# A change to a kernel

A Trainium2 kernel in raw Bass. Each change is traced through the code before it is run; then its result is given, and at the end why.

## The inputs

From the reference program:

~~~python
kernel_name = 'mk_flamingo_gated_d4_seqx_r8_8a6472'
~~~

The reference program's inputs, by name, type and shape:

~~~text
x: float32 [4, 512, 128]
ctx_1024: float32 [4, 77, 128]
mask_BxSxS2_bk0: bool [4, 512, 77]
mask_Bx1x1xS2_bf1: bool [4, 1, 1, 77]
g_xattn: float32 [4]
g_ffn: float32 [4]
L0_xattn_Wq: float32 [128, 128]
L0_xattn_bq: float32 [128]
L0_xattn_Wk: float32 [128, 128]
L0_xattn_bk: float32 [128]
L0_xattn_Wv: float32 [128, 128]
L0_xattn_bv: float32 [128]
L0_xattn_Wo: float32 [128, 128]
L0_xattn_bo: float32 [128]
L0_ffn_router_w: float32 [128, 8]
L0_ffn_router_b: float32 [8]
L0_ffn_expert_w: float32 [8, 128, 128]
L0_ffn_expert_b: float32 [8, 128]
L1_xattn_Wq: float32 [128, 128]
L1_xattn_Wk: float32 [128, 128]
L1_xattn_Wv: float32 [128, 128]
L1_xattn_gq: float32 [128]
L1_xattn_bq: float32 [128]
L1_xattn_gk: float32 [128]
L1_xattn_bk: float32 [128]
L1_xattn_gv: float32 [128]
L1_xattn_bv: float32 [128]
L1_ffn_gate_w: float32 [8, 128]
L1_ffn_wg: float32 [8, 512, 128]
L1_ffn_bg: float32 [8, 512]
L1_ffn_wi: float32 [8, 512, 128]
L1_ffn_bi: float32 [8, 512]
L1_ffn_wo: float32 [8, 128, 512]
L1_ffn_bo: float32 [8, 128]
L2_xattn_Wq: float32 [128, 1024]
L2_xattn_bq: float32 [1024]
L2_xattn_Wk: float32 [128, 1024]
L2_xattn_bk: float32 [1024]
L2_xattn_Wv: float32 [128, 1024]
L2_xattn_bv: float32 [1024]
L2_xattn_Wo: float32 [1024, 128]
L2_xattn_bo: float32 [128]
L2_ffn_g1: float32 [128]
L2_ffn_Wq: float32 [128, 128]
L2_ffn_Wdkv: float32 [128, 64]
L2_ffn_Wuk: float32 [64, 128]
L2_ffn_Wuv: float32 [64, 128]
L2_ffn_Wo: float32 [128, 128]
L2_ffn_g2: float32 [128]
L2_ffn_gate_w: float32 [128, 8]
L2_ffn_w1: float32 [8, 128, 256]
L2_ffn_w2: float32 [8, 256, 128]
L3_xattn_w_q: float32 [128, 128]
L3_xattn_b_q: float32 [128]
L3_xattn_w_k: float32 [128, 128]
L3_xattn_b_k: float32 [128]
L3_xattn_w_v: float32 [128, 128]
L3_xattn_b_v: float32 [128]
L3_xattn_w_o: float32 [128, 128]
L3_xattn_b_o: float32 [128]
L3_ffn_Wp1: float32 [128, 128]
L3_ffn_bp1: float32 [128]
L3_ffn_Wp2: float32 [128, 8]
L3_ffn_bp2: float32 [8]
L3_ffn_W1: float32 [8, 128, 256]
L3_ffn_b1: float32 [8, 256]
L3_ffn_W2: float32 [8, 256, 128]
L3_ffn_b2: float32 [8, 128]
L3_ffn_Wo: float32 [128, 128]
L3_ffn_bo: float32 [128]
~~~

## The kernel

This version passes the check below. Parts that the changes do not touch are left out, as marked.

~~~python
import numpy as np
import concourse.bass as bass
from concourse import mybir
from contextlib import ExitStack
F32 = mybir.dt.float32
BF16 = mybir.dt.bfloat16
F16 = mybir.dt.float16
I32 = mybir.dt.int32
U8 = mybir.dt.uint8
ALU = mybir.AluOpType
ACT = mybir.ActivationFunctionType
AX = mybir.AxisListType
B, S, D = 4, 512, 128
# ... lines 14 to 16 left out
P = 128
TB = S // P
# ... lines 19 to 31 left out
HALF = 4
# ... lines 33 to 35 left out
SEL = HID2 + J2 + J2 * D + 1
# ... lines 37 to 49 left out
X0, F0, X1, F1, X2, MLA, MOE, X3, F3 = range(9)
KV1 = 2
ROUNDS = {X0: 1, F0: 1, X1: 2, F1: 1, X2: 1, MLA: 2, MOE: 1, X3: 1, F3: 1}
TURNED = {X0: 1, F0: 1, X1: 2, F1: 1, X2: 1, MLA: 1, MOE: 0, X3: 1, F3: 1}
def before(table, s, kv):
    return sum(B * table[i] for i in range(s)) + (kv if s > X1 else 0)
ROUND0 = {s: before(ROUNDS, s, KV1) + (KV1 if s == X1 else 0) for s in range(9)}
TURN0 = {s: before(TURNED, s, 1) + (1 if s == X1 else 0) + (B - 1 if s == X0 else 0) for s in range(9)}
X_NEW = {X0: NT, F0: NT, X1: NT, F1: 2 * B, X2: NT, MLA: B, MOE: NT * E, X3: NT, F3: B}
XNEW0 = {s: 2 + sum(X_NEW[i] for i in range(s)) for s in range(10)}
LAYER = {X0: 0, X1: 1, X2: 2, X3: 3}
KV_PS0 = {X0: 0, X1: 2, X2: 3, X3: 3 + H}
KV_SB0 = {X0: 0, X3: 3}
FOLD = {X0: 0, X3: 1}
KEYED = {X0: 0, X1: 1, X3: 2}
SHARES = [(h, r, min(KEYS, r + P - (h * KEYS + r) % P)) for h in range(H)
          for r in (0, P - h * KEYS % P) if r < KEYS]
E0_LINKS = NT * (HALF - 1)
WARM = {MLA: 8, F3: 6}
FOLDS = 3 * H
BY_DVE = FOLDS // 3
EARLY = 3
HALVES = 2 * B
PARTS = 5
# ... lines 74 to 79 stand in the diff
RINGS = 3
HOLD = 4
SIGNS = 96
STACK = PIECES * PIECES * HD
# ... lines 84 to 86 left out
HELD = ((0, 0), (0, 1), (1, 1), (1, 2), (2, 3))
VWIDE = 2 * len(HELD) + 1
VCOLS = TB * VROW + 2 * (16 - VE)
def extra(k):
    for name, every, offset, first, count in (("keys", 16, -20, 1, B), ("queries", 16, -18, 1, B), ("values", 16, -6, 0, B),
                                              ("turn", 4, -3, 0, QUADS), ("out", 8, 15, 0, UNITS),
# ... lines 93 to 132 left out
class Chain:
    def __init__(self, eng, sem, base=0):
        self.eng, self.sem, self.base, self.k = eng, sem, base, 0
    def link(self, ins):
        self.k += 1
        ins.then_inc(self.sem, 1)
        self.eng.wait_ge(self.sem, self.base + self.k)
GROUPS = {
    "a": [("ident", P), ("hm", H), ("hg", H // RG), ("hk", len(HELD)), ("desc", E), ("gates", 8), ("ctxT", CK),
          ("0wq", D), ("0wk", D), ("0wv", D), ("0wo", D), ("0b", 3), ("0bo", D)],
    "k": [("1wq", D), ("1wkv", 2 * D), ("1gb", 4), ("1gv", 2 * D)],
# ... lines 144 to 148 left out
    "e": [("3wq", D), ("3wk", D), ("3wv", D), ("3wo", D), ("3b", 3), ("3bo", D), ("rot", P),
# ... lines 150 to 161 left out
def build(nc, x_in, packed, w_ffn1, w_moe, w_mla, split2, w_ffn3, rope, mask1, mask3, normed1, sums1, out):
    ctx = ExitStack()
    with ctx:
# ... lines 165 to 169 left out
        def w(name, rows=P):
            a, n = PLACE[name]
            return W[0:rows, a:a + n]
        x = sb("x", [P, NT, D])
        FT = sb("FT", [P, B * S])
# ... lines 175 to 180 left out
        VW = sb("VW", [P, B, NC, D])
        VBD = sb("VBD", [P, HK])
        att = sb("att", [P, 4, HK])
        PT = sb("PT", [P, 2, NC, P])
        C = sb("C", [P, B * HK])
        U = sb("U", [P, E * EXPERT])
# ... lines 187 to 223 left out
        xT_at = (xnT_s[:, :], q1_s[:, :])
# ... lines 225 to 229 left out
        cosT = U[:, 11264:11264 + S]
        sinT = U[:, 11264 + S:11264 + 2 * S]
# ... lines 232 to 240 left out
        xn3_at = (xn_s, PT[:, 1, 4:8, :], VW[:, B - 1, 0:4, :], VW[:, B - 1, 4:8, :])
# ... lines 242 to 266 left out
        rope_a, rope_b = PT[:, 0, 4:8, :].rearrange("p c n -> p (c n)"), PT[:, 1, 0:4, :].rearrange("p c n -> p (c n)")
# ... lines 268 to 309 left out
        ps = ctx.enter_context(nc.psum_tensor("ps", [P, 8, BANK], F32))
# ... lines 311 to 316 left out
        s_stats, s_aggr, s_ve, s_rstd, s_xn = map(sem, ("stats_done", "aggregated", "var_eps", "rstd_done", "normed"))
        turned, turned_sb = sem("turned"), sem("turned_copied")
# ... lines 319 to 323 left out
        q_ps, q_sb = sem("q_ps"), sem("q_sb")
        side_ps, side_sb, offset_set = sem("side_ps"), sem("side_sb"), sem("offset_set")
        rot_ps, roped = sem("rot_ps"), sem("roped")
        y_set, tables_set, scratch = sem("y_set"), sem("tables_set"), sem("scratch")
        kv_ps, kv_sb, kv_chain = sem("kv_ps"), sem("kv_sb"), sem("kv_chain")
        kbd, vbd, vw_ps, vw_sb, vw_bo = map(sem, ("kbd_done", "vbd_done", "vw_ps", "vw_sb", "vw_bo"))
# ... lines 330 to 343 left out
        e0_ps, e0_scaled, e0_added, e0_pair, e0_half, dve_chain = map(
            sem, ("e0_ps", "e0_scaled", "e0_added", "e0_pair", "e0_half", "dve_chain"))
# ... lines 346 to 365 left out
        def wait(eng, sm, value):
            if isinstance(value, int) and value <= 0:
                return
            eng.wait_ge(sm, value)
# ... lines 370 to 375 left out
        def cols(b, n=S):
            return bass.ds(b * n, n)
# ... lines 378 to 491 left out
        def _(pe):
            mm = pe.matmul
            ident = w("ident")
# ... lines 495 to 499 left out
            def turn(nth, rounds, s=None, b=0, bank=7):
                pe.wait_ge(s_xn, TB * rounds)
                two = s is not None and turn_bank(s, 1) != 7
                pe.wait_ge(turned_sb, nth if two else nth + 1)
# ... lines 504 to 508 left out
                t.then_inc(turned, 1)
            def prepare(s, after):
                starts(pe, s)
                ahead = 1 if turn_bank(s, 1) != 7 else 0
                if s in WARM:
                    pe.wait_ge(turned_sb, TURN0[s] + 1)
                    keep_warm(WARM[s])
                for b in range(B + ahead):
                    if b < B:
                        if b == 0 and ahead:
                            pe.wait_ge(turned_sb, TURN0[s] + 1)
# ... lines 520 to 522 left out
            def turned_copied(s, b):
                pe.wait_ge(turned_sb, TURN0[s] + b + 2)
# ... lines 525 to 530 left out
            def turn_weights(n):
                pe.wait_ge(w_ready, n + 1)
                pe.transpose(ps[:, 2, 0:P], w_all[:, :, :].rearrange("p t e -> p (t e)"), ident).then_inc(wT_ps, 1)
# ... lines 534 to 539 left out
            def fold_values(s, wo, b):
                n = FOLD[s] * B + b
                pe.wait_ge(vbd, n + 1)
                pe.wait_ge(vw_sb, n + (3 if s == X0 else 1))
# ... lines 544 to 550 left out
            def keys_values(s, part=None):
                if s in (X0, X3):
# ... lines 553 to 561 left out
                    if part == 2:
                        pe.wait_ge(kv_sb, KV_SB0[s] + 1)
                        mm(ps[:, 2, 0:CK], w("rot"), k3_s, start=True, stop=True).then_inc(kv_ps, 1)
                elif s == X1:
# ... lines 566 to 570 left out
                    mm(ps[:, 0, 0:D], minus_half[:, 0:1].to_broadcast([P, P]), w("1wq"), start=True, stop=True).then_inc(kv_ps, 1)
                else:
# ... lines 573 to 586 left out
                    for b in range(B):
                        if b >= 2:
                            pe.wait_ge(fold_act, FOLDS - BY_DVE + b - 1)
                        for c in range(NC):
                            m = P if c < NC - 1 else LAST
                            k = 3 * (b % 2) + c // 4
                            t = pe.transpose(ps[0:m, k, (c % 4) * D:(c % 4 + 1) * D], VWT[:, b, c * P:c * P + m],
                                             ident)
                        t.then_inc(fold_ps, 1)
            def cross(s):
# ... lines 597 to 617 left out
                def turn_probs(t):
                    pe.wait_ge(probs, t.n + n0 + 3)
                    if isinstance(t.n, int) and t.n == 0 and s in FOLD:
                        pe.wait_ge(vw_sb, (FOLD[s] + 1) * B + 1)
                    if s == X1 and t.n == 0:
                        pe.wait_ge(turned_sb, TURN0[X1] + 2 * B + 1)
                    for k in range(3):
# ... lines 625 to 627 left out
                        for c in range(4 * k, min(4 * k + 4, NC)):
                            m = P if c < NC - 1 else LAST
                            q = pe.transpose(ps[0:m, (3 if s == X2 else 4) + k, (c % 4) * P:(c % 4 + 1) * P],
                                             att[:, 2 + t.slot(2), c * P:c * P + m], ident)
# ... lines 632 to 656 left out
            def head_values():
                pe.wait_ge(extra_read, read("route", B - 1))
                pe.wait_ge(tables_set, 6)
                pe.wait_ge(kv_chain, 5)
                for j, (a, m) in enumerate(PART):
                    for b in range(B):
                        t = mm(ps[0:m, (3, 6, 7)[j], b * P:(b + 1) * P], ctx3[:, b, :, :].rearrange("p i k -> p (i k)")[:, a % 231:a % 231 + m],
                               w("3wv"), start=True, stop=True)
                    t.then_inc(vw_ps, 1)
                for b in range(B):
                    for j, (a, m) in enumerate(PART):
                        at = (3 * b + j) * 32
                        mm(ps[0:m, 2, at:at + 32], seen3[:, b, :, :].rearrange("p i k -> p (i k)")[:, a % 231:a % 231 + m],
                           even[:, :], start=True, stop=True)
                to = ps[:, 2, 3 * P:4 * P]
                mm(to, w("3b")[:, 2:3].to_broadcast([P, P]), w("3wo"), start=True, stop=False)
                mm(to, ident, w("3bo"), start=False, stop=True).then_inc(vw_ps, 1)
            def headwise(s, wo):
                n0, m0 = tiles_before(s), 0
                def score(t):
                    pe.wait_ge(shifted, n0 + t + 1)
                    if t % TB == 0:
                        pe.wait_ge(roped, t // TB + 1)
                    for g in range(RG):
                        rows = slice(32 * g, 32 * g + 32)
                        m = mm(ps[:, g, 0:GK], FT[rows, t * P:(t + 1) * P], KBG[rows, t // TB, :], start=True, stop=True)
# ... lines 683 to 686 left out
                def turn_exp(t, parts):
                    pe.wait_ge(expd, n0 + t + 3)
                    for j in parts:
                        a, m = PART[j]
                        pe.wait_ge(probsT, 3 * (n0 + t) + j + 1)
                        for g in range(RG):
                            q = pe.transpose(ps[0:m, 4 + j, g * P:(g + 1) * P],
                                             att[:, 2 + t % 2, g * GK + a:g * GK + a + m], ident)
                        q.then_inc(probsT_ps, 1)
                def weigh(t):
                    wait(pe, cross_taken, m0 + t)
# ... lines 698 to 704 left out
                                   start=False, stop=(j == 2))
                    q.then_inc(attn_out, 1)
                pe.wait_ge(kbd, KEYED[s] + 1)
                for k in range(NT + 3):
# ... lines 709 to 714 stand in the diff
                    if 0 <= k - 3 < NT:
                        output(k - 3)
                    if 0 <= k - 2 < NT:
                        turn_exp(k - 2, (1, 2))
# ... lines 719 to 724 stand in the diff
                x0 = XNEW0[MOE]
                def up(c, u):
                    e, j = divmod(u, J2)
                    pe.wait_ge(silu, c * units + UNIT0 + u - 1)
                    mm(ps[:, u % 2, :], W1M[:, e, j * P:(j + 1) * P], FT[:, cols(c)], start=True, stop=True)\
                        .then_inc(up_ps, 1)
                def down(c, u):
                    e, j = divmod(u, J2)
                    pe.wait_ge(silu, c * units + UNIT0 + u + 1)
# ... lines 734 to 739 left out
                for c in range(B):
                    pe.wait_ge(extra_read, read("rows", c))
                    up(c, 0)
                    for u in range(1, units):
                        up(c, u)
                        down(c, u - 1)
                        if c == 0 and u == 1:
                            keys_values(X3, 2)
                        if c == 0 and u == 2:
                            beside("route", B - 2)
                        if c == 0 and u == 4:
# ... lines 751 to 759 stand in the diff
                for u in us:
                    if u >= 6:
                        pe.wait_ge(ctx_sb, u - 5)
                    c = u // 2
# ... lines 764 to 784 left out
            def routed():
                def turn_rows(j):
# ... lines 787 to 791 left out
                    pe.transpose(ps[:, j % 2, 0:P], picked[:, j % RING, 0:D], ident).then_inc(got_ps, 1)
# ... lines 793 to 826 left out
            def turn_half(h):
                pe.wait_ge(s_xn, 2 * h + 2)
                pe.wait_ge(side_sb, side_turn(h))
                for i in range(2):
                    t = pe.transpose(half_of(h)[:, i * P:(i + 1) * P], xn_s[:, 2 * (h % 2) + i, :], ident)
                t.then_inc(side_ps, 1)
            def query_half(h):
                pe.wait_ge(side_sb, side_query(h))
                mm(half_of(h), w("0wq"), xnT_s[:, h % 2 * 2 * P:(h % 2 + 1) * 2 * P], start=True, stop=True).then_inc(side_ps, 1)
            def fold_piece(p):
                b = 2 + p // PARTS
                pe.wait_ge(vbd, b + 1)
                for i in range(2):
# ... lines 840 to 843 left out
                    if c == 0:
                        t = mm(to, ident, w("0bo"), start=False, stop=True)
# ... lines 846 to 871 left out
            turn(TURN0[X0], ROUND0[X0] + 1, s=X0, b=0)
            turned_copied(X0, 0)
            mm(ps[:, 6, :], w("0wq"), xnT_s[:, :], start=True, stop=True).then_inc(q_ps, 1)
# ... lines 875 to 877 left out
            def experts0(t):
                wait(pe, e0_scaled, t - 1)
                wait(pe, e0_added, t - 1)
# ... lines 881 to 884 left out
            pe.wait_ge(turned_sb, TURN0[F0] + B + 1)
            def turn_context():
                pe.wait_ge(s_xn, TB * (ROUND0[X1] - KV1 + 1))
                for i in range(TB):
                    t = pe.transpose(ps[:, 4, i * KEYS:(i + 1) * KEYS], kv_rows[0][:, i, :], ident[0:KEYS, 0:KEYS])
                t.then_inc(turned, 1)
            pe.wait_ge(consts, 2)
            for t in range(NT):
# ... lines 893 to 899 left out
                elif t == 2:
                    pe.wait_ge(turned_sb, TURN0[X1] + 1)
                    weighted_bias(0)
            def turn_x(b):
                pe.wait_ge(x_new, XNEW0[F0] + TB * (b + 1))
                pe.wait_ge(wb_added, B)
                pe.wait_ge(turned_sb, TURN0[X1] + b)
                for i in range(TB):
                    t = pe.transpose(ps[:, 5 - b % 2, i * P:(i + 1) * P], x[:, b * TB + i, :], ident)
                t.then_inc(turned, 1)
            def q1(b):
# ... lines 911 to 914 left out
                t.then_inc(q_ps, 1)
            def turn_q1(b):
                pe.wait_ge(s_xn, TB * (ROUND0[X1] + 2 * (b + 1)))
                pe.wait_ge(turned_sb, TURN0[X1] + B + b)
                for i in range(TB):
                    t = pe.transpose(ps[:, 5 - b % 2, i * P:(i + 1) * P], xn_at[(TURN0[X1] + B + b) % 2][:, i, :], ident)
                t.then_inc(turned, 1)
# ... lines 922 to 941 left out
            def latents(b):
                turned_copied(MLA, b)
                wait(pe, mla_sb, b)
                mm(ps[0:LAT, 6, :], w("mwd"), FT[:, cols(b)], start=True, stop=True).then_inc(mla_ps, 1)
                if b == 0:
                    pe.wait_ge(ld["moe"], 32)
                    mm(ps[:, 4, :], w_q, FT[:, cols(0)], start=True, stop=True).then_inc(first_ps, 1)
                elif b == 1:
                    mm(ps[:, 5, :], w_uk, c_s[0:LAT, cols(0)], start=True, stop=True).then_inc(first_ps, 1)
# ... lines 951 to 954 left out
            def beside(name, n):
# ... lines 956 to 962 left out
                if name == "keys":
                    t = mm(bank, w_uk, c_s[0:LAT, cols(n)], start=True, stop=True)
                elif name == "queries":
                    t = mm(bank, w_q, FT[:, cols(n)], start=True, stop=True)
# ... lines 967 to 974 left out
                elif name == "out":
                    pe.wait_ge(oT_sb, n + 1)
                    for i in range(TB):
                        t = pe.transpose(bank[:, block_of(i)], oT[:, block_of(i)], ident)
                elif name == "rows":
                    pe.wait_ge(s_xn, TB * (ROUND0[MOE] + n + 1))
                    for i in range(TB):
                        t = pe.transpose(bank[:, block_of(i)], xn_at[n % 2][:, i, :], ident)
                elif name == "route":
                    for i in range(TB):
                        at = n * S + i * P
                        t = mm(bank[:, i * E:(i + 1) * E], FT[:, at:at + P], w("mgw"), start=True, stop=True)
                elif name == "mix":
                    for i in range(TB):
                        t = pe.transpose(bank[:, block_of(i)], o_s[:, n * TB + i, :], ident)
# ... lines 990 to 993 left out
            def score(step, way):
# ... lines 995 to 998 left out
                wait(pe, qk_max, t - RINGS + 1)
                mm(ps[:, 2 * (t % RINGS), 0:(i + 1) * P], queries[0:STACK, n % HOLD, g, i * P:(i + 1) * P],
                   keys[0:STACK, n % HOLD, g, 0:(i + 1) * P], start=True, stop=True).then_inc(qk_ps, 1)
            def score_by_key(step, j):
# ... lines 1003 to 1006 left out
                wait(pe, kq_exp, t - RINGS + 1)
# ... lines 1008 to 1010 left out
            def weigh(n, j):
                u, m = divmod(n, 2)
                b, c = divmod(u, 2)
                if j == 0:
                    if n % 4 == 0:
                        pe.wait_ge(extra_read, read("values", b))
                    if m == 0:
                        wait(pe, oT_sb, u)
# ... lines 1019 to 1026 left out
            for k in STEPS:
# ... lines 1028 to 1042 left out
                if k == 16 * B + 7:
                    keys_values(X3, 0)
                if ahead:
                    score(k + LEAD, 3)
                if now:
# ... lines 1048 to 1082 stand in the diff
            mm(ps[:, 6, 0:B], w("wp1"), FT[:, S - 1:B * S:S], start=True, stop=True).then_inc(pol, 1)
            pe.wait_ge(pol_sb, 1)
            for b in range(B):
                t = mm(ps[:, 7, b * E:(b + 1) * E], hp_s[:, b:b + 1].to_broadcast([P, P]), w("wp2"),
# ... lines 1087 to 1089 left out
            def up3(t):
                pe.wait_ge(sel_done, t.n + 1)
                for f in range(J2):
                    mm(ps[:, 4 * t.slot(2) + f, :], sel[:, t.slot(2), f * P:(f + 1) * P], FT[:, cols(t.n)],
                       start=True, stop=True).then_inc(h3_ps, 1)
            def down3(t):
                wait(pe, r3_sb, t.n)
# ... lines 1097 to 1110 left out
        def _(act):
            go = act.activation
            ident = w("ident")
            act.wait_ge(ld["a"], 16)
            go(tg[:, :], w("gates"), ACT.Tanh).then_inc(tanh_done, 1)
            def turned_copy(s, b, k, copies):
                act.wait_ge(turned, TURN0[s] + k * B + b + 2)
                for dst, scale, bias in copies:
                    if bias is not None:
                        t = go(dst, ps[:, turn_bank(s, b), :], ACT.Identity, scale=scale, bias=bias)
# ... lines 1121 to 1124 left out
                t.then_inc(turned_sb, 1)
# ... lines 1126 to 1131 left out
            def fold_values(s, b):
                n = b + FOLD[s] * B
                act.wait_ge(vw_ps, n + (5 if s == X0 else 3))
                copy_vw(b, fold_bank(s, b)).then_inc(vw_sb, 1)
            def keys_values(s, part=None):
                if s in (X0, X3):
# ... lines 1138 to 1141 left out
                    if part in (0, None):
                        act.wait_ge(kv_ps, KV_PS0[s] + 1)
                        go(k_to, ps[:, k0, 0:CK], ACT.Identity, bias=b_[:, 1:2]).then_inc(kv_sb, 1)
                    if part in (1, None):
                        act.wait_ge(kv_ps, KV_PS0[s] + 2)
                        go(vT_s, ps[:, k0 + 1, 0:CK], ACT.Identity, bias=b_[:, 2:3]).then_inc(kv_sb, 1)
# ... lines 1148 to 1161 left out
            def cross(s, scale):
                n0 = tiles_before(s)
                k0 = 3 if s == X2 else 4
                def stage(t):
                    act.wait_ge(scores, t.n + n0 + 1)
                    q = FT[:, bass.ds(t.n * P, P)]
# ... lines 1168 to 1171 left out
                def exponent(t):
                    if s == X1:
                        act.wait_ge(rowmax, t.n + n0 + 1)
                        act.wait_ge(probsT_ps, t.n * 3 + 3 * n0 + 3)
                        wait(act, recip, t.n + n0 - 1)
                        for h in range(SPLIT, H):
                            keys = slice(h * KEYS, (h + 1) * KEYS)
                            go(att[:, 2 + t.slot(2), keys], att[:, t.slot(2), keys], ACT.Exp,
                               bias=mx[:, t.slot(2), h:h + 1], accum_out=rs[:, t.slot(2), h:h + 1])
# ... lines 1181 to 1197 left out
                def last_queries(t):
                    if isinstance(t.n, int) and t.n == 1:
                        queries1(B - 1)
                        act.wait_ge(turned_sb, TURN0[X1] + 2 * B + 1)
# ... lines 1202 to 1210 left out
            def head_values(n):
                act.wait_ge(vbd, B + 1)
                if n == VWIDE - 1:
                    act.wait_ge(vw_ps, 10)
                    go(bias_h, ps[:, 2, 3 * P:4 * P], ACT.Copy, scale=tg[:, 3:4]).then_inc(vw_sb, 1)
                    return
                (j, i), pair = HELD[n % len(HELD)], n % len(HELD)
                m, mine = PART[j][1], slice(i * HD, (i + 1) * HD)
                if n < len(HELD):
                    act.wait_ge(vw_ps, 7 + j)
                    go(VH[0:m, :, j, :, mine], ps[0:m, (3, 6, 7)[j], :].rearrange("p (b g r) -> p b g r", b=B, g=RG)[:, :, :, mine],
                       ACT.Copy, scale=w("hk", m)[:, pair:pair + 1]).then_inc(vw_sb, 1)
                else:
# ... lines 1224 to 1229 stand in the diff
                    act.wait_ge(shifted, n0 + t + 2)
                    act.wait_ge(probsT_ps, 3 * (n0 + t) + 3)
                    go(att[:, 2 + t % 2, :], att[:, t % 2, :], ACT.Exp, scale=scale).then_inc(expd, 1)
                def take(t):
# ... lines 1234 to 1243 left out
                        go(PH[0:m, RG * j:RG * (j + 1), :].rearrange("p c n -> p (c n)"), ps[0:m, 4 + j, :], ACT.Copy)\
                            .then_inc(probsT, 1)
                for k in range(NT + 3):
                    if k == 2:
# ... lines 1248 to 1253 stand in the diff
                        take(k - 3)
                    if 0 <= k - 2 < NT:
                        copy_turned(k - 2, (1, 2))
            def gate_exp(n, chain, src, dst):
# ... lines 1258 to 1262 left out
            def hidden():
                units = E * J2
                for c in range(B):
                    for u in range(units):
                        act.wait_ge(up_ps, c * units + UNIT0 + u + 1)
                        act.wait_ge(down_ps, c * units + UNIT0 + u + 1)
                        go(hh[:, u % 2, :], ps[:, u % 2, :], ACT.Silu).then_inc(silu, 1)
                        if c == 0 and u == 4:
# ... lines 1271 to 1278 stand in the diff
            def routed():
                def rows(j):
                    act.wait_ge(got_ps, j + 1)
                    if j >= 2:
                        act.wait_ge(gi_ps, 2 * (j - 1))
                    go(pickedT[:, j % 2, :], ps[:, j % 2, 0:P], ACT.Copy).then_inc(got_sb, 1)
                def swish(j):
# ... lines 1286 to 1288 left out
                    for c in range(J1):
# ... lines 1290 to 1292 left out
                        go(sg1[:, k, c * P:(c + 1) * P], ps[:, 2 + 2 * k, c * P:(c + 1) * P], ACT.Silu,
                           bias=chosen1[:, k, at:at + 1]).then_inc(silu1, 1)
# ... lines 1295 to 1311 left out
            def normed_half(h):
                if h == 2:
                    act.wait_ge(offset_set, 2)
                for i in range(2):
                    k = 2 * h + i
                    go(xn_s[:, 2 * (h % 2) + i, :], x[:, k, :], ACT.Identity, scale=rstd[:, k:k + 1],
                       bias=offset[:, k:k + 1]).then_inc(s_xn, 1)
# ... lines 1319 to 1321 left out
            def queries_half(h):
                act.wait_ge(side_ps, side_query(h) + 1)
                go(FT[:, 2 * h * P:2 * (h + 1) * P], half_of(h), ACT.Identity, bias=w("0b")[:, 0:1]).then_inc(side_sb, 1)
# ... lines 1325 to 1363 left out
            act.wait_ge(q_ps, B)
            go(FT[:, cols(0)], ps[:, 6, :], ACT.Identity, bias=w("0b")[:, 0:1]).then_inc(q_sb, 1)
            act.wait_ge(q_sb, B)
            first_cross()
            starts(act, F0)
            for b in range(B):
                turned_copy(F0, b, 0, [(FT[:, cols(b)], None, None)])
                go(VW[:, b, :, :], ident.unsqueeze(1).to_broadcast([P, NC, D]), ACT.Copy, scale=0.0).then_inc(zeros_set, 1)
            gate_exp(0, 3, G[:, 1, :, :], G[:, 2, :, :])
            def scale0(t):
                act.wait_ge(e0_ps, t + 1)
                wait(act, e0_pair, t - 1)
                wait(act, e0_half, t - 1)
# ... lines 1377 to 1380 left out
            def context1():
                act.wait_ge(turned, TURN0[X1] + 1)
                go(kT_s, ps[:, 4, 0:CK], ACT.Identity, scale=w("1gb")[:, 2:3], bias=w("1gb")[:, 3:4])\
                    .then_inc(turned_sb, 1)
# ... lines 1385 to 1392 left out
            def turned_x(b):
                act.wait_ge(turned, TURN0[X1] + b + 2)
                if b >= 2:
                    act.wait_ge(q_ps, B + b - 1)
                go(xT_at[b % 2], ps[:, 5 - b % 2, :], ACT.Copy).then_inc(turned_sb, 1)
            def queries1(b):
                act.wait_ge(turned, TURN0[X1] + B + b + 2)
                go(FT[:, cols(b)], ps[:, 5 - b % 2, :], ACT.Identity, scale=w("1gb")[:, 0:1],
                   bias=w("1gb")[:, 1:2]).then_inc(turned_sb, 1)
            def normed_q1(b):
                nth = TURN0[X1] + B + b
                act.wait_ge(offset_set, 2 * b + 4)
                act.wait_ge(turned, nth)
                for i in range(TB):
                    k = b * TB + i
                    go(xn_at[nth % 2][:, i, :], ps[:, Q1_BANK[b], i * D:(i + 1) * D], ACT.Identity,
                       scale=rstd[:, k:k + 1], bias=offset[:, k:k + 1]).then_inc(s_xn, 2)
# ... lines 1410 to 1413 left out
            act.wait_ge(turned_sb, TURN0[X1] + B + 2)
# ... lines 1415 to 1422 left out
            act.wait_ge(turned_sb, TURN0[X1] + B + 4)
            second_cross()
            starts(act, F1)
            for b in range(B):
                turned_copy(F1, b, 0, [(FT[:, cols(b)], None, None)])
            def take_projected(us):
                for u in us:
                    c = u // 2
                    act.wait_ge(kv_ps, KV_PS0[X2] + u + 1)
                    go((kT2, vT2)[u % 2][c], ps[:, u % 6, 0:CK], ACT.Identity,
                       bias=w("2b")[:, 8 + 8 * (u % 2) + c:9 + 8 * (u % 2) + c]).then_inc(ctx_sb, 1)
# ... lines 1434 to 1445 left out
            for b in range(B):
                turned_copy(X2, b, 0, [(FT[:, cols(b)], None, None)])
            act.wait_ge(turned_sb, TURN0[X2] + B + 1)
# ... lines 1449 to 1451 left out
            for b in range(B):
                turned_copy(MLA, b, 0, [(FT[:, cols(b)], w("mg")[:, 0:1], None)])
                act.wait_ge(mla_ps, b + 1)
                go(c_s[0:LAT, cols(b)], ps[0:LAT, 6, :], ACT.Copy).then_inc(mla_sb, 1)
# ... lines 1456 to 1462 left out
            def beside(name, n):
# ... lines 1464 to 1486 left out
                elif name == "turn":
                    wait(act, neg_set, n)
                    t = go(negT[SIGNS:SIGNS + PIECES * WAYS, :], ps[SIGNS:SIGNS + PIECES * WAYS, 7, :], ACT.Copy)
                elif name == "rows":
                    t = go(FT[:, cols(n)], bank, ACT.Copy, scale=w("mg")[:, 1:2])
# ... lines 1492 to 1494 left out
            def exponent(step, j):
                n, g = divmod(step, WAYS)
                t = WAYS * step + j
                if g == 0 and j == 0:
                    wait(act, pv_ps, n - 1)
# ... lines 1500 to 1502 left out
            for k in STEPS:
                if k >= 13 and (k - 13) % 8 == 0 and (k - 13) // 8 < UNITS:
# ... lines 1505 to 1518 left out
                if k == 60:
                    gate_exp_moe(0)
                if k == 16 * B + 7:
# ... lines 1522 to 1543 stand in the diff
            for b in range(B):
                turned_copy(F3, b, 0, [(FT[:, cols(b)], None, None)])
            act.wait_ge(pol, 1)
            go(hp_s[:, :], ps[:, 6, 0:B], ACT.Gelu, bias=w("bp1")).then_inc(pol_sb, 1)
            def gelu3(t):
                sl = t.slot(2)
                wait(act, r3_ps, t.n - 1)
                for f in range(J2):
                    act.wait_ge(h3_ps, t.n * J2 + f + 1)
                    go(hh3[:, sl, f, :], ps[:, 4 * sl + f, :], ACT.Gelu, bias=sel[:, sl, HID2 + f:HID2 + f + 1])\
                        .then_inc(h3_sb, 1)
            def result3(t):
                act.wait_ge(r3_ps, t.n + 1)
                wait(act, o3_ps, t.n)
                go(r_s[:, :, :].rearrange("p i d -> p (i d)"), ps[:, 2, :], ACT.Identity,
                   bias=sel[:, t.slot(2), SEL - 1:SEL]).then_inc(r3_sb, 1)
            skewed_loop(act, [(result3, 1), (gelu3, 0)], B, 2)
        @block.gpsimd
        def _(pool):
# ... lines 1563 to 1588 left out
            def headwise(s):
                m0 = 0
                pool.wait_ge(vw_sb, VWIDE + 5)
                pool.wait_ge(s_xn, TB * (ROUND0[s] + B))
# ... lines 1593 to 1605 left out
            pool.wait_ge(s_xn, TB)
# ... lines 1607 to 1632 left out
            pool.wait_ge(s_xn, TB * ROUND0[X1])
# ... lines 1634 to 1687 left out
            def split(side, b, ops):
                rest, pieces, chain, flat_set = ((k_rest, k_pieces, k_chain, k_flat), (q_rest, q_pieces, q_chain, q_flat))[side]
                done, spilled = ((k_split, k_spilled), (q_split, q_spilled))[side]
                for op in ops:
                    if op == 0:
                        pool.wait_ge(flat_set, b + 1)
                        wait(pool, spilled, 16 * b)
# ... lines 1695 to 1733 left out
            def spread(n):
                wait(pool, diag_set, WAYS * n - 2)
# ... lines 1736 to 1778 left out
        def _(dve):
# ... lines 1780 to 1800 left out
            def normed(n, n_turn, src, dst, b, rms=None, rows=P, rounds=1):
                dve.wait_ge(s_rstd, n + 1)
                if n_turn is not None:
                    wait(dve, turned, n_turn)
                for i in range(TB):
                    k = b * TB + i
                    if rms is not None:
                        ts(dst(i), src(i), rms[0:rows, k:k + 1], None, ALU.mult).then_inc(s_xn, 1)
                    else:
                        ts(dst(i), src(i), mv[0:rows, k, 0:1], rstd[0:rows, k:k + 1], ALU.subtract, ALU.mult)\
                            .then_inc(s_xn, rounds)
# ... lines 1812 to 1820 left out
            def norm_x(s, first=0):
                moments_of_x(s, first)
                for b in range(B):
# ... lines 1824 to 1826 left out
                    else:
                        normed(ROUND0[s] + b, TURN0[s] + b, rows_of(x, b), xn_of(TURN0[s] + b), b)
            def norm_y(s, n, rms):
                for b in range(B):
                    normed(n + b, TURN0[s] + b, rows_of(y, b), xn_of(TURN0[s] + b), b, rms=rms)
            def row(t, b, i):
                return t[:, tok(b, i), :].rearrange("p t d -> p (t d)")
            def block_keys(s):
                dst = KBG.rearrange("p b (h k) -> p b h k", k=KEYS)
                if s == X1:
                    dve.wait_ge(turned_sb, TURN0[X1] + 1)
# ... lines 1838 to 1910 left out
            def headwise(s):
# ... lines 1912 to 1921 left out
                def divide(t):
                    dve.wait_ge(attn_out, n0 + t + 3)
                    wait(dve, cross_ps, m0 + t - 1)
                    v.reciprocal(over_sum, ps[:, 7, P:2 * P]).then_inc(recip, 1)
                    dve.wait_ge(recip, n0 + t + 1)
                    tt(weighed_h[:, t % 2, :], ps[:, 7, 0:P], over_sum, ALU.mult).then_inc(probs, 1)
                for k in range(NT + 2):
                    if k < NT:
# ... lines 1930 to 1935 stand in the diff
                    if k >= TB * B - B + 2 and k - (NT - TB + 2) < EARLY:
                        b = k - (NT - TB + 2)
                        dve.wait_ge(x_new, XNEW0[s] + (b + 1) * TB)
                        moments(ROUND0[s + 1] + b, rows_of(x, b), b)
            def gate(s, n, base, tanh):
                c = Chain(dve, gate_chain, base)
# ... lines 1942 to 1989 left out
            moe_chain = Chain(dve, gate_chain, TOP1 + TOP2)
# ... lines 1991 to 2027 left out
            def experts():
                units = E * J2
                per = E * TB
                x0 = XNEW0[MOE]
                for c in range(B):
                    for e in range(E):
                        dve.wait_ge(down_ps, c * units + UNIT0 + (e + 1) * J2 + 2)
# ... lines 2035 to 2042 left out
                            beside("route", B - 1)
                            choose_experts(1)
                        if c == 0 and e == 5:
# ... lines 2046 to 2053 stand in the diff
                        if c >= 1 and e == 4:
                            normed_x3(c - 1)
            def mix_and_moments(b):
                xb, yb = x[:, b * TB:(b + 1) * TB, :], y[:, b * TB:(b + 1) * TB, :]
                stt(xb, yb, tg[:, 6:7], xb, ALU.mult, ALU.add).then_inc(x_mixed, 1)
                dve.wait_ge(x_mixed, b + 1)
                moments(ROUND0[X3] + b, rows_of(x, b), b)
# ... lines 2061 to 2066 stand in the diff
                dve.wait_ge(kv_ps, KV_PS0[X3] + 2)
                c = key_chain
                perb = lambda a: a.rearrange("p (b k) -> p b k", k=KEYS)
                table = lambda a: a[:, 0:KEYS].unsqueeze(1).to_broadcast([P, B, KEYS])
                c.link(v.tensor_copy(seen, mask3_u8[:, :]))
                c.link(tt(perb(kA_s), perb(k3_s), table(cosT), ALU.mult))
                c.link(tt(perb(kB_s), perb(ps[:, 2, 0:CK]), table(sinT), ALU.mult))
# ... lines 2074 to 2090 left out
            def dispatch():
                c = Chain(dve, rank_chain)
# ... lines 2093 to 2139 left out
                c = Chain(dve, plan_chain)
# ... lines 2141 to 2204 left out
            v.tensor_copy(identb[:, :], w("ident")).then_inc(bf_done, 1)
# ... lines 2206 to 2218 left out
            dve.wait_ge(kv_sb, KV_SB0[X3])
# ... lines 2220 to 2222 left out
            tt(w("1wq"), means_s, w("1wq"), ALU.add).then_inc(consts, 1)
# ... lines 2224 to 2260 left out
            def moments_of_q1(b):
                dve.wait_ge(q_ps, B + b + 1)
# ... lines 2263 to 2284 left out
            for b in range(B):
                normed(ROUND0[X2] + b, TURN0[X2] + b, rows_of(x, b), xn_of(TURN0[X2] + b), b)
# ... lines 2287 to 2303 left out
            for b in range(B):
                if b + 1 < B:
                    normed(n0 + b + 1, None, rows_of(x, b + 1), rows_of(y, b + 1), b + 1)
                nth = TURN0[MLA] + b
                dve.wait_ge(s_xn, TB * (n0 + min(2 * b + 2, B + b)))
# ... lines 2309 to 2312 left out
            def largest(step, way):
                n, g = divmod(step, WAYS)
                t, i = WAYS * step + way, TB - 1 - way
                if g == 0 and way == 0:
                    wait(dve, nm_split, n - 1)
                dve.wait_ge(qk_ps, t + 1)
                wait(dve, qk_max, t - 1)
# ... lines 2320 to 2322 left out
            def beside(name, n):
                if name == "out":
# ... lines 2325 to 2328 left out
                    v.reciprocal(rec[:, :, :, :].unsqueeze(4), o[:, :, :, :, HD:VE]).then_inc(dve_chain, 1)
                    dve.wait_ge(dve_chain, E0_LINKS + n + 1)
# ... lines 2331 to 2360 left out
                    weigh_experts(0)
                    rows_for_experts(B - 2)
            starts(dve, MOE)
            rows_for_experts(B - 1)
# ... lines 2365 to 2381 stand in the diff
            dve.wait_ge(y_set, 1)
            moments_of_x(F3, EARLY)
            for b in range(B):
                normed(ROUND0[F3] + b, None, rows_of(x, b), rows_of(y, b), b)
            for b in range(B):
                yb = y[:, b * TB:(b + 1) * TB, :]
                dve.wait_ge(turned, TURN0[F3] + b + 2)
# ... lines 2389 to 2391 left out
            c = Chain(dve, dve_chain, E0_LINKS + UNITS + 2 * B)
# ... lines 2393 to 2406 left out
            def select(t):
                wait(dve, r3_ps, t.n - 1)
                wait(dve, r3_sb, t.n - 1)
# ... lines 2410 to 2427 left out
def _pack(i):
    f = np.float32
    ident = np.eye(P, dtype=f)
    rot = np.zeros((P, P), f)
    for k in range(0, P, 2):
        rot[k + 1, k] = -1.0
        rot[k, k + 1] = 1.0
# ... lines 2435 to 2437 left out
    v = {
        "ident": ident,
        "hg": (np.arange(P)[:, None] // HD % (H // RG) == np.arange(H // RG)[None, :]).astype(f),
        "hk": np.stack([(a + np.arange(P)) // KEYS == i for (a, _), i in ((PART[j], i) for j, i in HELD)], 1).astype(f),
# ... lines 2442 to 2445 left out
        "0wq": i["L0_xattn_Wq"].T, "0wk": i["L0_xattn_Wk"].T, "0wv": i["L0_xattn_Wv"].T, "0wo": i["L0_xattn_Wo"].T,
# ... lines 2447 to 2450 left out
        "1wq": i["L1_xattn_Wq"], "1wkv": np.concatenate([i["L1_xattn_Wk"], i["L1_xattn_Wv"]], 1),
# ... lines 2452 to 2469 left out
        "3wq": i["L3_xattn_w_q"], "3wk": i["L3_xattn_w_k"], "3wv": i["L3_xattn_w_v"], "3wo": i["L3_xattn_w_o"],
        "3b": np.stack([i["L3_xattn_b_q"], i["L3_xattn_b_k"], i["L3_xattn_b_v"]], 1),
        "3bo": _rows(i["L3_xattn_b_o"]), "rot": rot,
# ... lines 2473 to 2534 left out
~~~

## The check

Each version is built for the chip and then run in the instruction-level simulator with its race detector on. The run must end, and the outputs must be finite and agree with the reference within bounds. A version can fail by a data race, a semaphore race, a deadlock, NaN or inf, wrong values, a read of memory that it has not written, or a refusal by the build. The simulator fills memory that was never written with NaN and refuses most reads of bytes that still belong to an earlier tile. The race detector takes semaphore waits and drains, with what follows from them, as order. Queue order serves between TensorE's matmuls and transposes, except in the row-tile case below; on another engine it does not order a compute instruction's write after an earlier compute instruction's read, whatever the distance. It also counts as data races, when nothing orders them, two engines on one PSUM bank and 32-partition quadrant, reads included; two matmuls from different row tiles of one tiling mode into one bank and quadrant; and two Pool instructions in which different Q7 cores both read or both write the same 16 partitions, the cores being counted from each operand's start partition. A wait on an engine's compute instruction covers its earlier compute instructions. Most reads of SBUF or PSUM bytes last written under another tensor's name are refused, padding included.

## Change 1, to the kernel above

~~~diff
--- before.py
+++ after.py
@@ -74,6 +74,7 @@
 AHEAD = 2
 UNIT0 = 2
 Q1_BANK = (2, 3, 6, 7)
+ROT_BANK = (3, 3, 6, 7)
 UNITS, QUADS, WAYS = 2 * B, 4 * B, 4
 LEAD = 8
 LAG = 5
@@ -709,6 +710,9 @@
                     if k < NT:
                         score(k)
                     if k == 0:
+                        turn_x3(B - 1)
+                    if k == 1:
+                        q3(B - 1)
                         rotate(B - 1)
                     if 0 <= k - 2 < NT:
                         turn_exp(k - 2, (0,))
@@ -719,6 +723,23 @@
                         if k == 2:
                             pe.wait_ge(roped, B)
                         weigh(k - 2)
+            def turn_x3(b):
+                pe.wait_ge(s_xn, TB * (ROUND0[X3] + b + 1))
+                pe.wait_ge(vw_sb, VWIDE + 5)
+                pe.wait_ge(turned_sb, TURN0[X3] + b)
+                for i in range(TB):
+                    t = pe.transpose(ps[:, 7, i * P:(i + 1) * P], xn3_at[b][:, i, :], ident)
+                t.then_inc(turned, 1)
+            def q3(b):
+                turned_copied(X3, b)
+                pe.wait_ge(q_sb, b + B)
+                wait(pe, roped, b)
+                mm(ps[:, 6, :], w("3wq"), xT_at[b % 2], start=True, stop=True).then_inc(q_ps, 1)
+            def rotate(b):
+                pe.wait_ge(q_sb, b + B + 1)
+                wait(pe, roped, b)
+                mm(ps[:, ROT_BANK[b], :], w("rot"), FT[:, b * S:(b + 1) * S], start=True, stop=True)\
+                    .then_inc(rot_ps, 1)
             def experts():
                 units = E * J2
                 per = E * TB
@@ -751,9 +772,16 @@
                             beside("rows", B - 1)
                         if c == 0 and u == 6:
                             beside("route", B - 1)
-                        if c == 2 and u == 4:
+                        if c == 1 and u == 5:
                             head_values()
+                        if c >= 2 and u == 1:
+                            rotate(c - 2)
+                        if c >= 1 and u == 12:
+                            turn_x3(c - 1)
+                        if c >= 1 and u == 14:
+                            q3(c - 1)
                     down(c, units - 1)
+                rotate(B - 2)
             def project2(us):
                 pe.wait_ge(ld["c"], 16)
                 pe.wait_ge(turned_sb, TURN0[F1] + B + 1)
@@ -1048,35 +1076,7 @@
                     score_by_key(k, 2)
             pe.wait_ge(ld["moe"], 32)
             experts()
-            def turn_x3(b):
-                pe.wait_ge(s_xn, TB * (ROUND0[X3] + b + 1))
-                pe.wait_ge(turned_sb, TURN0[X3] + b)
-                for i in range(TB):
-                    t = pe.transpose(ps[:, 7 if b % 2 == 0 else 3, i * P:(i + 1) * P], xn3_at[b][:, i, :], ident)
-                t.then_inc(turned, 1)
-            def q3(b):
-                turned_copied(X3, b)
-                pe.wait_ge(q_sb, b + B)
-                mm(ps[:, 6, :], w("3wq"), xT_at[b % 2], start=True, stop=True).then_inc(q_ps, 1)
-            def rotate(b):
-                pe.wait_ge(q_sb, b + B + 1)
-                wait(pe, roped, b - 1)
-                mm(ps[:, 7 if b == B - 1 else 4 + b % 2, :], w("rot"), FT[:, b * S:(b + 1) * S], start=True, stop=True)\
-                    .then_inc(rot_ps, 1)
-            pe.wait_ge(vw_sb, VWIDE + 5)
-            turn_x3(0)
-            turn_x3(1)
-            q3(0)
             starts(pe, X3)
-            rotate(0)
-            q3(1)
-            turn_x3(2)
-            rotate(1)
-            q3(2)
-            turn_x3(3)
-            rotate(2)
-            q3(3)
-            pe.wait_ge(turned_sb, TURN0[X3] + B + 1)
             headwise(X3, w("3wo"))
             prepare(F3, None)
             pe.wait_ge(turned_sb, TURN0[F3] + B + 1)
@@ -1224,6 +1224,14 @@
                     act.wait_ge(vw_ps, 10)
                     go(OH[0:m, :, j, mine], ps[0:m, 2, 0:3 * P].rearrange("p (b j r) -> p b j r", b=B, j=3)[:, :, j, 0:HD],
                        ACT.Copy, scale=w("hk", m)[:, pair:pair + 1]).then_inc(vw_sb, 1)
+            def turned_x3(b):
+                act.wait_ge(turned, TURN0[X3] + b + 2)
+                if b >= 2:
+                    act.wait_ge(q_ps, 2 * B + b - 1)
+                go(xT_at[b % 2], ps[:, 7, :], ACT.Copy).then_inc(turned_sb, 1)
+            def queries3(b):
+                act.wait_ge(q_ps, 2 * B + b + 1)
+                go(FT[:, cols(b)], ps[:, 6, :], ACT.Identity, bias=w("3b")[:, 0:1]).then_inc(q_sb, 1)
             def headwise(s, scale):
                 n0, m0 = tiles_before(s), 0
                 def exponent(t):
@@ -1248,6 +1256,9 @@
                         act.wait_ge(roped, B)
                     if 0 <= k - 1 < NT:
                         exponent(k - 1)
+                    if k == 1:
+                        turned_x3(B - 1)
+                        queries3(B - 1)
                     if 0 <= k - 2 < NT:
                         copy_turned(k - 2, (0,))
                     if 0 <= k - 3 < NT:
@@ -1271,8 +1282,12 @@
                             beside("rows", B - 1)
                         if c == 0 and u == 9:
                             gate_exp_moe(1)
-                        if 6 <= (c - 2) * units + u < 6 + VWIDE:
-                            head_values((c - 2) * units + u - 6)
+                        if 6 <= (c - 1) * units + u < 6 + VWIDE:
+                            head_values((c - 1) * units + u - 6)
+                        if c >= 1 and u == 12:
+                            turned_x3(c - 1)
+                        if c >= 1 and u == 14:
+                            queries3(c - 1)
             def gate_exp_moe(half):
                 at = half_of_tiles[half]
                 gate_exp(2 + half, TOP1 + TOP2 + 11 + 17 * half, GM[:, 10, at, 0:1], GM[:, 11, at, 0:1])
@@ -1522,22 +1537,6 @@
                     keys_values(X3, 0)
             hidden()
             go(hp_s[:, :], w("gates")[:, 0:B], ACT.Exp)
-            def turned_x3(b):
-                act.wait_ge(turned, TURN0[X3] + b + 2)
-                if b >= 2:
-                    act.wait_ge(q_ps, 2 * B + b - 1)
-                go(xT_at[b % 2], ps[:, 7 if b % 2 == 0 else 3, :], ACT.Copy).then_inc(turned_sb, 1)
-            def queries3(b):
-                act.wait_ge(q_ps, 2 * B + b + 1)
-                go(FT[:, cols(b)], ps[:, 6, :], ACT.Identity, bias=w("3b")[:, 0:1]).then_inc(q_sb, 1)
-            turned_x3(0)
-            turned_x3(1)
-            queries3(0)
-            queries3(1)
-            turned_x3(2)
-            queries3(2)
-            turned_x3(3)
-            queries3(3)
             headwise(X3, HD ** -0.5)
             starts(act, F3)
             go(hp_s[:, :], w("gates")[:, 0:B], ACT.Gelu)
@@ -1930,6 +1929,9 @@
                         largest(k)
                         shift(k)
                     if k == 0:
+                        normed_x3(B - 1)
+                        rope3(B - 2)
+                    if k == 1:
                         rope3(B - 1)
                     if 0 <= k - 2 < NT:
                         divide(k - 2)
@@ -2046,8 +2048,10 @@
                             weigh_experts(1)
                         if c == 0 and e == 6:
                             rope_keys()
-                        if c == 1 and e == 2:
+                        if c == 0 and e == 7:
                             fill_keys()
+                        if c >= 2 and e == 2:
+                            rope3(c - 2)
                         if c >= 1 and e == 1:
                             dve.wait_ge(x_new, c * per + x0)
                             mix_and_moments(c - 1)
@@ -2061,6 +2065,13 @@
             def normed_x3(b):
                 normed(ROUND0[X3] + b, None, rows_of(x, b), lambda i: xn3_at[b][:, i, :], b)
             key_chain = Chain(dve, kv_chain, 2)
+            roping = Chain(dve, dve_chain, E0_LINKS + UNITS)
+            def rope3(b):
+                dve.wait_ge(rot_ps, b + 1)
+                roping.link(tt(rope_a, FT[:, cols(b)], cosT, ALU.mult))
+                roping.link(tt(rope_b, ps[:, ROT_BANK[b], :], sinT, ALU.mult))
+                tt(FT[:, cols(b)], rope_a, rope_b, ALU.add).then_inc(roped, 1)
+                dve.wait_ge(roped, b + 1)
             def rope_keys():
                 dve.wait_ge(ld["e"], 32)
                 dve.wait_ge(ld["rope"], 16)
@@ -2365,17 +2376,6 @@
             experts()
             starts(dve, X3)
             mix_and_moments(B - 1)
-            roping = Chain(dve, dve_chain, E0_LINKS + UNITS)
-            def rope3(b):
-                dve.wait_ge(rot_ps, b + 1)
-                roping.link(tt(rope_a, FT[:, cols(b)], cosT, ALU.mult))
-                roping.link(tt(rope_b, ps[:, 7 if b == B - 1 else 4 + b % 2, :], sinT, ALU.mult))
-                tt(FT[:, cols(b)], rope_a, rope_b, ALU.add).then_inc(roped, 1)
-                dve.wait_ge(roped, b + 1)
-            rope3(0)
-            normed_x3(B - 1)
-            rope3(1)
-            rope3(2)
             headwise(X3)
             starts(dve, F3)
             ts(bo3[:, :], w("3fbo"), 0.3, None, ALU.mult).then_inc(y_set, 1)
~~~

### Trace

1. Hunks in order.
   - `ROT_BANK = (3, 3, 6, 7)` is added: PSUM banks for `rotate`.
   - PE `headwise`: k=0 gets `turn_x3(3)`; k=1 gets `q3(3)` and `rotate(3)` (banks 7, 6, 7).
   - PE `turn_x3`, `q3` and `rotate` move before `experts`. `turn_x3` now always uses bank 7 and contains `pe.wait_ge(vw_sb, VWIDE + 5)`. `q3` and `rotate` wait on `roped` b.
   - PE `experts`: `head_values` moves from c=2,u=4 to c=1,u=5. `rotate(c-2)` goes at u=1, `turn_x3(c-1)` at u=12, `q3(c-1)` at u=14, and `rotate(2)` after the loop.
   - PE tail: the old sequence with its waits is removed, including the single `vw_sb` wait that stood after `experts()`.
   - ACT: `turned_x3` and `queries3` move up, reading banks 7 and 6. b=3 is handled in `headwise` k=1.
   - ACT `hidden`: `head_values(n)` starts at c=1,u=6. `turned_x3(c-1)` goes at u=12 and `queries3(c-1)` at u=14.
   - ACT tail: the old calls are removed.
   - DVE: `normed_x3(3)` and `rope3(2)` go at headwise k=0, `rope3(3)` at k=1. `fill_keys` moves to c=0,e=7, and `rope3(c-2)` goes at e=2. The `roping` chain on `dve_chain` moves up, and the old tail calls are removed.

2. Names. PE `headwise` calls `turn_x3`, `q3` and `rotate`, which are now defined later in the same block function but before `headwise(X3, ...)` is called. ACT `headwise` finds `turned_x3` above it. On DVE, `rope3` and `roping` are defined before the `experts()` call. Nothing is unbound. The moved operands keep their kinds: PE reads SBUF and writes PSUM, and DVE's `rope_b` product reads one PSUM tensor.

3. Is bank 7 reused too soon? `turn_x3(b)` waits only for `turned_sb` ≥ TURN0+b, which was a two-bank distance. The copy of b-1 brings `turned_sb` to TURN0+b+1. `q3(b-1)` stands earlier on PE and runs `turned_copied(X3, b-1)`, whose `pe.wait_ge(turned_sb, TURN0[s] + b + 2)` evaluates to TURN0+b+1. PE passes that wait before issuing `turn_x3(b)`, so the copy has read bank 7. For b=3, `q3(2)` at c=3,u=14 serves. Closed.

4. Rotation banks. `rotate(1)` reuses bank 3 and waits `roped` ≥ 1, which `rope3(0)` increments after reading the bank. `rotate(2)` uses bank 6 after `q_sb` ≥ 2+B+1, so `queries3(2)` has read it. `q3(3)` writes bank 6 after `roped` ≥ 3, so `rope3(2)` has read it. `rotate(3)` in bank 7 comes after `q_sb` ≥ 8, and `queries3(3)` follows `turned_x3(3)` on ACT through `q_ps`, since `q3(3)` waited for that copy. These orders hold.

5. For b=0, the earlier holder of bank 7 is `head_values`: j=2 writes bank `(3, 6, 7)[j]`. The guard is `vw_sb` ≥ VWIDE + 5. `HELD` has five pairs, so VWIDE = 2*5+1 = 11 and the threshold is 16.

6. Who raises `vw_sb` to 16? In ACT `head_values`, n=0..4 write VH, n=5..9 write OH, and n=10 writes `bias_h`. Each carries one `then_inc(vw_sb, 1)`, eleven in all. Before them, `turn_probs` for X0 waits for (0+1)*B+1 = 5. Sixteen is therefore 5 earlier increments plus all eleven, which fits the Pool's `pool.wait_ge(vw_sb, VWIDE + 5)` before it uses the finished tables. Some of the X0 increment sites are left out, but both waits fit a base of 5.

7. When do the eleven come? The condition is `6 <= (c - 1) * units + u < 6 + VWIDE`. At c=1, n = u-6: u=6 gives n=0, u=11 gives n=5, u=12 gives n=6. With `units` = E*J2 (u=14 and e=7 occur, consistent with 16), u=15 gives n=9, and n=10 falls at c=2,u=0. A larger `units` would put n=10 at c=1,u=16, still after u=12.

8. PE by hand at c=1. At u=5 come `up(1,5)`, `down(1,4)` and `head_values()`, whose four `vw_ps` increments take 6 to 10. Units 6 to 11 follow. At u=12, `up(1,12)` and `down(1,11)` come first and then `turn_x3(0)`, which waits for `s_xn`, then for `vw_sb` ≥ 16. Nothing after this wait is issued until it passes: not the transposes, not `up(1,13)`, not `down(1,12)`.

9. ACT by hand at c=1. At u=12 it waits `up_ps` ≥ units+2+12+1, supplied by `up(1,12)`, and the matching `down_ps` count. If that passes, it runs SiLU and then `head_values(6)`, the seventh increment, so `vw_sb` = 5+7 = 12. Next in the same iteration is `turned_x3(0)`: `act.wait_ge(turned, TURN0[X3] + b + 2)`. Its last increment comes from `t.then_inc(turned, 1)` in the PE's `turn_x3(0)`.

10. Can anything break this? PE needs `vw_sb` 16 and has 12; the missing four are `head_values(7)` to `head_values(10)`, all behind ACT's wait on `turned`. ACT needs the transposes behind PE's wait on `vw_sb`. Even without `turned_x3(0)`, ACT at u=13 would need `up_ps` from `up(1,13)`, also behind the PE wait, and would stop at 12. The Trainium skill's architecture overview states that engines have their own instruction streams and meet only through semaphores, so no later instruction of either stream can step past. DVE shows no printed `vw_sb` increment. Base 5 would have to be at least 9 for PE to pass, and then the threshold would not cover `bias_h` for the Pool either.

11. Could an earlier fault come first? `fill_keys` moves to c=0,e=7, after `rope_keys` at e=6 on the same queue, which keeps the chain's order. Its body, and the other readers of its buffers, are among omitted lines. `head_values` on PE at c=1,u=5 still waits for `extra_read`, `tables_set` 6 and `kv_chain` 5. Should one of these not arrive that early, the result is again a stall. The banks of `down` are left out, so banks 2 and 3 beside it cannot be checked, though `head_values` already ran within `experts` there.

12. Weighing. The rotation banks and the single bank 7 close by steps 3 and 4. The guard that used to stand after all of `experts()` now sits at c=1,u=12, while its last increment is scheduled at c=2,u=0. That is a circular wait between PE and ACT on every schedule. A race from the earlier `fill_keys` is only possible, through unseen lines. The forecast is a deadlock.

Verdict before the run: it deadlocks (chance of passing: 3 in 100).

### Result

The version deadlocked.

~~~text
DeadlockException: Deadlock detected!
simulate(): machine quiescent with 9 timeline(s) still parked — deadlock:
  Core 0: PE waits for ACT, ACT waits for PE.
  The program has branches, so an instruction said to be still to come may never run.
  Core 0: PE is stuck at I-5502 (EventSemaphore, just before kernel.py:731): vw_sb (Sem147) is 12 and must be >= 16. ACT I-9353 (Activation, kernel.py:1225) would add 1, but comes 4 instructions after I-9347, where ACT is stuck; 3 more instructions would add to it.
  Core 0: ACT is stuck at I-9347 (Activation, kernel.py:1231): turned (Sem119) is 30 and must be >= 31. PE I-5506 (Matmult, kernel.py:731) would add 1, but comes 4 instructions after I-5502, where PE is stuck; 7 more instructions would add to it.
  Core 0: PL is stuck at I-10823 (TensorTensor, kernel.py:1568): var_eps (Sem116) is 39 and must be >= 40. DVE I-14789 (TensorScalarPtr, kernel.py:1799) would add 1, but comes 29 instructions after I-14753, where DVE is stuck; 6 more instructions would add to it.
  Core 0: SP is stuck at I-483 (DMACopy, kernel.py:489): x_new (Sem121) is 134 and must be >= 223. PL I-10834 (TensorTensor, kernel.py:1597) would add 1, but comes 7 instructions after I-10823, where PL is stuck; 91 more instructions would add to it.
  Core 0: DVE is stuck at I-14753 (EventSemaphore, just before kernel.py:2040): down_ps
~~~

## Trying a fix

Steps 9 and 10 found it: PE wants `vw_sb` 16 at 12, ACT wants `turned` 31 at 30. Banks 3, 6 and 7 are read only by the first `len(HELD)` copies, so block 0 needs 10; later blocks keep 16, guarding bank 2 and the tables before `headwise`.

~~~diff
--- before.py
+++ after.py
@@ -726,5 +726,5 @@
             def turn_x3(b):
                 pe.wait_ge(s_xn, TB * (ROUND0[X3] + b + 1))
-                pe.wait_ge(vw_sb, VWIDE + 5)
+                pe.wait_ge(vw_sb, (len(HELD) if b == 0 else VWIDE) + 5)
                 pe.wait_ge(turned_sb, TURN0[X3] + b)
                 for i in range(TB):
~~~

ACT issues `head_values(4)` at c=1, u=10, before `turned_x3(0)`, so 10 arrives without PE's new transposes. The count 16 comes at c=2, u=0, well before `turn_x3(1)` at u=12, so that wait closes too. The stall may have hidden a race: the earlier `fill_keys`, table copies and rotations use buffers and banks whose other users are partly left out. The wait arithmetic itself is firm. Chance of passing: 77 in 100.

The patched version passed the check.

The run confirms that ten increments suffice for block 0 and that sixteen arrive in time for the later blocks; the patched version was not run on a chip. The patch cures the cycle and keeps every move of the change. "Read only by" holds among the `head_values` copies: `queries3` also reads bank 6. Blocks 1 to 3 wait for more than bank 7 needs; the full wait could stand at the head of `headwise` instead.

## Why change 1 failed

A wait may count only increments that the other engine can issue without what stands behind that wait. This follows from in-order queues that meet through semaphores. Before the change the full-count wait stood after all of `experts()`, when PE had already issued everything that ACT's `head_values` steps depended on, and no `turned_x3` stood between those steps.

A chip would hang too: by the code both queues wait on semaphore increments that only the other has still to make, and the Trainium skill's page on debugging hangs names an unsatisfiable set of semaphore waits as a cause.

The trace in hindsight. The forecast was right, and steps 8 to 10 decided it.

Step 11 leaves the earlier `fill_keys` open, because its body and the other readers of its buffers are left out. The patched version does not touch that move and passed, which settles that doubt for the simulator, as it does the banks beside `down`. Steps 6 and 10 rested partly on unprinted X0 increments; the count in the message confirms their base of 5. Step 7 inferred `units` of 16, on which the deadlock does not depend.

To carry over. When a block with a semaphore wait moves from after a loop into it, count how many increments the other engine has issued by that trip and whether the rest need anything that stands behind the moved wait, be it the moved block or a later trip of the loop. If they do, wait there only for the increments that release the reused bank, and keep the full count at a point that the rest can reach and that still comes before their first use.
